# A change to a kernel

A Trainium2 kernel in raw Bass. Each change is traced through the code before it is run; then its result is given, and at the end why.

## The inputs

From the reference program:

~~~python
kernel_name = 'mk_adj_preln_d2_adj_r2_4b70e5'
_drawn_inputs = setup_inputs
def setup_inputs(seed: int=0):
    np.random.seed(seed)
    _w = jnp.asarray
    def _rec_inputs():
        import jax
        import jax.numpy as jnp
        _gk = jax.random.key(seed)
        x = -0.0002928 + 1 * jax.random.normal(jax.random.fold_in(_gk, 1), (4096, 256), jnp.float32)
        _a = jax.random.bernoulli(jax.random.fold_in(_gk, 2), 0.00390625, (4096, 4096))
        _a = jnp.logical_or(_a, jnp.swapaxes(_a, -1, -2))
        _a = jnp.logical_or(_a, jnp.eye(4096, dtype=bool))
        adj = _a
        return (x, adj)
    x, adj = _rec_inputs()
    def _L0_gnn_setup():
        import jax, jax.numpy as jnp
        import numpy as np
        N = 4096
        D_IN = 256
        D_HID = 512
        D_OUT = 256
        N_NEIGHS = 16
        key = jax.random.key(seed)
        k1, k2, k3 = jax.random.split(key, 3)
        x = jax.random.normal(k1, (N, D_IN), dtype=jnp.float32)
        rows = jnp.arange(N)[:, None]
        cols = (rows + 1 + jnp.arange(N_NEIGHS)[None, :]) % N
        fake_edge_mask = jnp.zeros((N, N), dtype=jnp.bool_).at[rows, cols].set(True)
        real_edge_mask = jnp.zeros((N, N), dtype=jnp.bool_)
        W1 = jax.random.normal(k2, (D_IN, D_HID), dtype=jnp.float32) * (1.0 / np.sqrt(D_IN))
        b1 = jnp.zeros((D_HID,), dtype=jnp.float32)
        W2 = jax.random.normal(k3, (D_HID, D_OUT), dtype=jnp.float32) * (1.0 / np.sqrt(D_HID))
        b2 = jnp.zeros((D_OUT,), dtype=jnp.float32)
        return {'x': x, 'real_edge_mask': real_edge_mask, 'fake_edge_mask': fake_edge_mask, 'W1': W1, 'b1': b1, 'W2': W2, 'b2': b2}
    _L0_gnn_all = _L0_gnn_setup()
    _L0_gnn_in = {k: v for k, v in _L0_gnn_all.items() if k in ('W1', 'b1', 'W2', 'b2')}
    del _L0_gnn_all
    def _L1_gnn_setup():
        import jax, jax.numpy as jnp
        import numpy as np
        N = 4096
        D = 256
        NEG = -1e+30
        key = jax.random.key(seed)
        ks = jax.random.split(key, 5)
        neuron_states = jax.random.normal(ks[0], (N, D), dtype=jnp.float32)
        adjacency = jax.random.bernoulli(ks[1], 0.05, (N, N))
        Wq = jax.random.normal(ks[2], (D, D), dtype=jnp.float32) / np.sqrt(D)
        Wk = jax.random.normal(ks[3], (D, D), dtype=jnp.float32) / np.sqrt(D)
        Wv = jax.random.normal(ks[4], (D, D), dtype=jnp.float32) / np.sqrt(D)
        return {'neuron_states': neuron_states, 'adjacency': adjacency, 'Wq': Wq, 'Wk': Wk, 'Wv': Wv}
    _L1_gnn_all = _L1_gnn_setup()
    _L1_gnn_in = {k: v for k, v in _L1_gnn_all.items() if k in ('Wq', 'Wk', 'Wv')}
    del _L1_gnn_all
    return {'x': x, 'adj': adj, 'L0_gnn_W1': _L0_gnn_in['W1'], 'L0_gnn_b1': _L0_gnn_in['b1'], 'L0_gnn_W2': _L0_gnn_in['W2'], 'L0_gnn_b2': _L0_gnn_in['b2'], 'L1_gnn_Wq': _L1_gnn_in['Wq'], 'L1_gnn_Wk': _L1_gnn_in['Wk'], 'L1_gnn_Wv': _L1_gnn_in['Wv']}
def setup_inputs(seed=0):
    import zlib
    import numpy as np
    out = dict(_drawn_inputs(seed))
    spreads = {'L0_gnn_b1': (0.0, 0.1), 'L0_gnn_b2': (0.0, 0.1)}
    factors = {}
    for name, (base, spread) in spreads.items():
        noise = np.random.default_rng([zlib.crc32(name.encode()), seed]).standard_normal(out[name].shape)
        drawn = base * np.exp(spread * noise) if base else spread * noise
        out[name] = jnp.asarray(drawn.astype(out[name].dtype))
    for name, factor in factors.items():
        out[name] = (out[name] * factor).astype(out[name].dtype)
    return out
~~~

## The kernel

This version passes the check below. Parts that the changes do not touch are left out, as marked.

~~~python
import math
from contextlib import ExitStack
import concourse.bass as bass
from concourse import mybir
F32, F16, U8 = mybir.dt.float32, mybir.dt.float16, mybir.dt.uint8
I32, U32 = mybir.dt.int32, mybir.dt.uint32
ALU, ACT, AX = mybir.AluOpType, mybir.ActivationFunctionType, mybir.AxisListType
P = 128
N, D, HID = 4096, 256, 512
CH = 512
NC = N // CH
KT = N // P
TC = CH // P
DH = D // P
HB = HID // P
GR = 4
GW = N // GR
NW = GW // 128
NEIGH = 16
PAIRS = N // 2
EPS = 1e-5
SCAN_AT = [2, 5, 7, 16]
TR_H2_AT = [20, 23]
EARLY = 2
FIRST_SCAN_AT = [12, 16, 22, 28]
H_SCALE = 2048.0
P_SCALE = 16384.0
NEG = -1.0e30
NEG_FLOOR = -5.0e29
TINY = 1e-30
ST_RING, X_RING, QK_RING = 8, 8, 2
AHEAD = 2
LAG = 5
V_W = D + 2
class Chain:
    def __init__(self, engine, sem, per):
        self.engine, self.sem, self.per = engine, sem, per
    def begin(self, chunk):
        self.chunk, self.n = chunk, 0
    def then(self, instruction):
        instruction.then_inc(self.sem, 1)
        self.n += 1
        self.engine.wait_ge(self.sem, self.chunk * self.per + self.n)
    def end(self):
        assert self.n == self.per, (self.n, self.per)
def build(nc, x, adj, w1, b1, w2, b2, wq, wk, wv, out):
    x2_dram = nc.dram_tensor("x2_scratch", (N, D), F32, kind="Internal").ap()
    h_dram = nc.dram_tensor("h_scratch", (N, 2 * D), F16, kind="Internal").ap()
    with ExitStack() as ctx:
        mem = Memory(nc, ctx)
        sync0, pool0, vector0, scalar0, tensor0 = layer0(nc, mem, x, adj, w1, b1, w2, b2, wq, wk, wv, h_dram, x2_dram)
        sync1, pool1, vector1, scalar1, tensor1 = layer1(nc, mem, adj, x2_dram, out)
        block = ctx.enter_context(nc.Block())
        @block.sync
        def _(sp):
            sync1(sp, sync0(sp))
        @block.gpsimd
        def _(pool):
            pool0(pool)
            pool1(pool)
        @block.vector
        def _(dve):
            vector1(dve, vector0(dve))
        @block.scalar
        def _(act):
            scalar1(act, scalar0(act))
        @block.tensor
        def _(pe):
            tensor1(pe, tensor0(pe))
class Memory:
    BIG, SMALL = 64 * 1024, 52 * 1024
    def __init__(self, nc, ctx):
        self.nc, self.ctx = nc, ctx
        self.h2t = self.sb("h2t", [P, DH, 2, N], F16)
        self.v_hi = self.sb("v_hi", [P, KT, V_W], F16)
        self.v_lo = self.sb("v_lo", [P, KT, D], F16)
        self.ident = self.sb("ident", [P, P], F32)
        self.ones = self.sb("ones", [P, P], F32)
        self.ident16 = self.sb("ident16", [P, P], F16)
        self.a_sp = self.sb("a_sp", [P, DH, 2, D], F16)
        self.exp_scale = self.sb("exp_scale", [P, 1], F32)
        self.wvt = self.sb("wvt", [P, DH, D], F32)
        self.big = self.sb("big", [P, self.BIG], U8)
        self.small = self.sb("small", [P, self.SMALL], U8)
        self.adj_pair = self.sb("adj_pair", [P, 2, N], U8)
        self.rows_a = self.sb("rows_a", [P, TC, D], F32)
        self.rows_b = self.sb("rows_b", [P, TC, D], F32)
        self.rows_c = self.sb("rows_c", [P, TC, D], F32)
        self.banks = ctx.enter_context(nc.psum_tensor("banks", [P, 8, CH], F32))
    def sb(self, name, shape, dt):
        return self.ctx.enter_context(self.nc.sbuf_tensor(name, shape, dt))
    def sem(self, name):
        return self.ctx.enter_context(self.nc.semaphore(name))
class Cut:
    def __init__(self, place):
        self.place, self.at = place, 0
    def __call__(self, shape, dt):
        size = {F32: 4, F16: 2, U8: 1, mybir.dt.int8: 1}[dt] * math.prod(shape)
        part = self.place[:, self.at:self.at + size].bitcast(dt)
        self.at += size
        names = "abcd"[:len(shape)]
        return part.rearrange(f"p ({' '.join(names)}) -> p {' '.join(names)}",
                              **dict(zip(names[1:], shape[1:]))) if len(shape) > 1 else part
def layer0(nc, mem, x, adj, w1, b1, w2, b2, wq, wk, wv, h_dram, x2_dram):
    sb, sem = mem.sb, mem.sem
    ident, ones, ident16 = mem.ident, mem.ones, mem.ident16
    h2t, v_hi, v_lo = mem.h2t, mem.v_hi, mem.v_lo
    a_sp, exp_scale, wvt = mem.a_sp, mem.exp_scale, mem.wvt
    cut = Cut(mem.big)
    h_j = cut([KT, 2, D], F16)
    adj_t = cut([NW, CH, 4], U8)
    adj_blk = cut([CH // 32, GW], U8)
    assert cut.at == mem.BIG
    cut = Cut(mem.small)
    st = cut([ST_RING, CH], F16)
    act_t = cut([HB, CH], F32)
    w1_sb = cut([DH, HID], F32)
    w2_sb = cut([HB, D], F32)
    cum = cut([2, PAIRS], F16)
    hid_t = cut([DH, CH], F32)
    h_nat = cut([TC, 2, D], F16)
    sign_out = cut([PAIRS], mybir.dt.int8)
    thr_diag = cut([TC, P], F32)
    thr_b = cut([CH], F32)
    h_16 = cut([2, D], F16)[0:NEIGH, :, :]
    fill_t = cut([CH], F16)[0:NEIGH, :]
    h2_st = cut([2, TC, D], F16)
    assert cut.at <= mem.SMALL
    adj_nat = mem.adj_pair
    x_in, x2_sb, h32 = mem.rows_a, mem.rows_b, mem.rows_c
    b1_sb = sb("b1_sb", [P, HB], F32)
    b2_b = sb("b2_b", [P, D], F32)
    sixteen_i = sb("sixteen_i", [P, P], F16)
    j_col = sb("j_col", [P, KT], F32)
    half_col = sb("half_col", [P, 2], F32)
    acc = sb("acc", [P, TC, 2], F32)
    thr = sb("thr", [P, 3, TC], F32)
    fill_na = sb("fill_na", [P, TC, NEIGH], F16)
    fill_run = sb("fill_run", [P, TC, NEIGH], F16)
    fill_need = sb("fill_need", [P, TC], F32)
    sixteen = sb("sixteen", [P, 1], F32)
    pool_pad = sb("pool_pad", [P, 1], F32)
    fill = sb("fill", [P, TC, NEIGH], F16)
    stats = sb("stats", [P, TC, 6], F32)
    mv = sb("mv", [P, TC, 2], F32)
    rs = sb("rs", [P, TC, 2], F32)
    var = sb("var", [P, TC], F32)
    wait_pad = sb("wait_pad", [P, 1], F32)
    std = sb("std", [P, TC], F32)
    inv = sb("inv", [P, TC, 2], F32)
    x_all = h2t[:, :, :, :].rearrange("p h s n -> p (h s n)").bitcast(F32).rearrange("p (k m) -> p k m", k=KT)
    scratch = v_lo[:, :, :].rearrange("p k m -> p (k m)").bitcast(F32)
    def part(at, width):
        return scratch[:, at * KT:(at + width) * KT].rearrange("p (t n) -> p t n", n=width)
    ln1_set = (part(0, 6), part(6, 2), part(8, 1)[:, :, 0], part(9, 1)[:, :, 0], part(10, 2), part(12, 2))
    ln2_set = (stats, mv, var[:, :], std[:, :], inv, rs)
    wq_sb, wk_sb, wv_sb, a_f = (act_t[:, i, :].rearrange("p (h d) -> p h d", h=DH) for i in range(4))
    b2_sb = hid_t[0:1, 0, 0:D]
    j_int = hid_t[:, 1, 0:KT].bitcast(I32)
    a_abs = sb("a_abs", [P, 4], F32)
    sc = sb("sc", [1, 4], F32)
    res_ps = mem.banks[:, 0:2, :]
    hid_ps = mem.banks[:, 2:4, :]
    mlp_ps = mem.banks[:, 4:6, :].rearrange("p b (t d) -> p (b t) d", d=D)
    thr_ps = mem.banks[:, 6, :]
    tr_ps = mem.banks[:, 7, :].bitcast(F16).rearrange("p (s n) -> p s n", s=2)
    a_ps = mem.banks[:, 2, :].rearrange("p (h d) -> p h d", h=DH)
    wvt_ps = mem.banks[:, 3, :].rearrange("p (h d) -> p h d", h=DH)
    m_ps = mem.banks[:, 4, 0:P + 1]
    b2_ps = mem.banks[:, 5, 0:D]
    w_loaded = sem("mlp_weights_loaded")
    x_loaded = [sem(f"x_loaded{i}") for i in range(2)]
    qkv_loaded, shared_consts, zeroed = sem("qkv_loaded"), sem("shared_consts"), sem("zeroed")
    a_copied = sem("a_copied")
    a_done, wvt_done, b2_done, row_done, bc_done = sem("a_done"), sem("wvt_done"), sem("b2_done"), sem("row_done"), sem("bc_done")
    max_ready, scale_ready, setup_chain, setup_done, b2_ready = sem("a_max_ready"), sem("scale_ready"), sem("setup_chain"), sem("setup_done"), sem("b2_ready")
    xin_biased = sem("xin_biased")
    consts = sem("l0_consts")
    pool_chain = sem("l0_pool_chain")
    h_scaled, h_hi_done, h_lo_done, h_stored = sem("h_scaled"), sem("h_hi_done"), sem("h_lo_done"), sem("h_stored")
    h_relu, h16_loaded, ln_ready = sem("h_relu"), sem("h16_loaded"), sem("ln_ready")
    ln1_chain, prep_chain, ln2_chain = sem("ln1_chain"), sem("prep_chain"), sem("ln2_chain")
    nat_loaded = [sem(f"nat_loaded{i}") for i in range(2)]
    blk_loaded, scanned, transposed, counted = sem("blk_loaded"), sem("scanned"), sem("transposed"), sem("counted")
    tile_read, diag_ready, need_ready = sem("tile_read"), sem("diag_ready"), sem("need_ready")
    thr_done, fill_tr_done, thr_copied, fill_copied = sem("thr_done"), sem("fill_tr_done"), sem("thr_copied"), sem("fill_copied")
    st_ready, st_used, hnat_loaded, res_done = sem("st_ready"), sem("st_used"), sem("hnat_loaded"), sem("res_done")
    hid_in_ready, hid_done, act_ready, mlp_done = sem("hid_in_ready"), sem("hid_done"), sem("act_ready"), sem("mlp_done")
    xin_loaded, x2_added, x2_stored = sem("xin_loaded"), sem("x2_added"), sem("x2_stored")
    std1_done, std2_done, var2_ready = sem("std1_done"), sem("std2_done"), sem("var2_ready")
    ln2_ready, h2_relu, h2_hi, h2_lo = sem("ln2_ready"), sem("h2_relu"), sem("h2_hi"), sem("h2_lo")
    h2_tr, h2_copied, v_stored = sem("h2_tr"), sem("h2_copied"), sem("v_stored")
    def rows(t, c):
        return t[bass.ds(c * CH, CH), :].rearrange("(t p) m -> p t m", p=P)
    def sync(sp):
        def load_nat(c, t):
            n = c * TC + t
            if not (isinstance(c, int) and n < 2):
                sp.wait_ge(scanned, n - 1)
                sp.wait_ge(tile_read, n - 1)
            sp.dma_start(adj_nat[:, t % 2, :], adj[bass.ds(c * CH + t * P, P), :]).then_inc(nat_loaded[t % 2], 16)
        def load_blk(c):
            if not (isinstance(c, int) and c == 0):
                sp.wait_ge(transposed, c)
            for g in range(GR):
                src = adj[bass.ds(c * CH, CH), g * GW:(g + 1) * GW].rearrange("(i c) m -> c i m", c=32)
                sp.dma_start(adj_blk[32 * g:32 * (g + 1), :, :], src).then_inc(blk_loaded, 16)
        load_nat(0, 0)
        load_nat(0, 1)
        HW = NW // 2
        def in_k_order(t, half, g, m):
            return t[g * GW + half * HW * P:g * GW + (half + 1) * HW * P, :]\
                .rearrange("(w r b) m -> r w (b m)", r=32, b=4)
        for half in range(2):
            for g in range(GR):
                sp.dma_start(x_all[32 * g:32 * (g + 1), 16 * half:16 * (half + 1), :]
                             .rearrange("p (w b) m -> p w (b m)", b=4), in_k_order(x, half, g, D))\
                    .then_inc(x_loaded[half], 16)
            if half == 0:
                load_nat(0, 2)
                load_nat(0, 3)
        load_blk(0)
        for dst, src in ((wq_sb, wq), (wk_sb, wk), (wv_sb, wv)):
            sp.dma_start(dst, src.rearrange("(o p) d -> p o d", p=P)).then_inc(qkv_loaded, 16)
        sp.dma_start(b1_sb[:, :], b1.rearrange("(o p) -> p o", p=P), allow_slow_non_contiguous=True).then_inc(w_loaded, 16)
        sp.dma_start(b2_sb, b2.rearrange("(a n) -> a n", a=1)).then_inc(w_loaded, 16)
        sp.dma_start(w1_sb, w1.rearrange("(o p) n -> p o n", p=P)).then_inc(w_loaded, 16)
        sp.dma_start(w2_sb, w2.rearrange("(o p) n -> p o n", p=P)).then_inc(w_loaded, 16)
        load_nat(1, 0)
        load_nat(1, 1)
        load_blk(1)
        def store_h(half):
            sp.wait_ge(h_hi_done, HW * (half + 1))
            sp.wait_ge(h_lo_done, HW * (half + 1))
            for g in range(GR):
                sp.dma_start(in_k_order(h_dram, half, g, 2 * D), h_j[32 * g:32 * (g + 1), 16 * half:16 * (half + 1), :, :]
                             .rearrange("p (w b) s m -> p w (b s m)", b=4)).then_inc(h_stored, 16)
# ... lines 238 to 262 left out
        def finish_rows(c):
            sp.wait_ge(x2_added, c + 1)
            sp.dma_start(rows(x2_dram, c), x2_sb[:, :, :]).then_inc(x2_stored, 16)
        def store_values(c):
            sp.wait_ge(h2_hi, c + 1)
            sp.wait_ge(h2_lo, c + 1)
            sp.dma_start(v_hi[:, bass.ds(c * TC, TC), 0:D], h2_st[:, 0, :, :]).then_inc(v_stored, 16)
            sp.dma_start(v_lo[:, bass.ds(c * TC, TC), :], h2_st[:, 1, :, :]).then_inc(v_stored, 16)
# ... lines 271 to 276 left out
        def adjacency_read():
            sp.wait_ge(scanned, TC * NC)
            sp.wait_ge(tile_read, TC * NC)
        def values_stored():
            store_values(NC - 1)
            sp.wait_ge(x2_stored, 16 * NC)
            sp.wait_ge(v_stored, 32 * NC)
# ... lines 284 to 305 left out
        def falses(c, t):
            pool.wait_ge(nat_loaded[t % 2], 16 * (c * 2 + t // 2 + 1))
            if t == 0 and not (isinstance(c, int) and c == 0):
                pool.wait_ge(diag_ready, c)
            if not (isinstance(c, int) and c == 0 and t == 0):
                pool.wait_ge(tile_read, TC * c + t)
            nc.gpsimd.tensor_tensor(pool_pad[:, :], sixteen[:, :], sixteen[:, :], ALU.subtract)
            nc.gpsimd.tensor_copy(fill_na[:, t, :], adj_nat[:, t % 2, 0:NEIGH]).then_inc(tile_read, 1)
        def need(c, t):
            pool.wait_ge(scanned, TC * c + t + 1)
            nc.gpsimd.tensor_tensor(fill_need[:, t:t + 1], sixteen[:, :], cum[:, t % 2, PAIRS - 1:PAIRS],
                                    ALU.subtract).then_inc(need_ready, 1)
        def ln2_low(c):
            pool.wait_ge(h2_hi, c + 1)
            if not (isinstance(c, int) and c == 0):
                pool.wait_ge(v_stored, 32 * c)
                pool.wait_ge(h2_tr, 2 * c)
            nc.gpsimd.tensor_tensor(h2_st[:, 1, :, :], h32[:, :, :], h2_st[:, 0, :, :], ALU.subtract)\
                .then_inc(h2_lo, 1)
        def bias_rows(c):
            pool.wait_ge(xin_loaded, 16 * (c + 1))
            for t in range(TC):
                nc.gpsimd.tensor_tensor(x_in[:, t, :], x_in[:, t, :], b2_b[:, :], ALU.add).then_inc(xin_biased, 1)
        def h_low(w):
            k = slice(4 * w, 4 * (w + 1))
            pool.wait_ge(h_hi_done, w + 1)
            nc.gpsimd.tensor_tensor(h_j[:, k, 1, :], x_all[:, k, :], h_j[:, k, 0, :], ALU.subtract)\
                .then_inc(h_lo_done, 1)
        def chunk(c, more=True):
            if more:
                for t in range(TC - 1):
                    falses(c + 1, t)
                    need(c + 1, t)
            bias_rows(c)
            if more:
                falses(c + 1, TC - 1)
            ln2_low(c - 1)
            if more:
                need(c + 1, TC - 1)
# ... lines 345 to 371 left out
        def row_stats(src, stats, tiles):
            for t in tiles:
                last = nc.vector.bn_stats(stats[:, t, :], src[:, t, :])
            return last
        def row_var(last, chain, ready, at, tiles):
            stats, mv, var = at[0:3]
            chain.then(last)
            nc.vector.memset(wait_pad[:, :], 0.0)
            for t in range(tiles):
                last = nc.vector.bn_aggr(mv[:, t, :], stats[:, t, :])
            chain.then(last)
            nc.vector.tensor_single_scalar(var, mv[:, :, 1], EPS, ALU.add).then_inc(ready, 1)
        def row_scale(chain, done, before, at):
            mv, var, std, inv, rs = at[1:]
            dve.wait_ge(done, before)
            chain.then(nc.vector.reciprocal(inv[:, :, 0], std))
            chain.then(nc.vector.tensor_tensor(inv[:, :, 1], inv[:, :, 0], inv[:, :, 0], ALU.mult))
            chain.then(nc.vector.scalar_tensor_tensor(inv[:, :, 1], inv[:, :, 1], -0.5 * H_SCALE, var,
                                                      ALU.mult, ALU.mult))
            chain.then(nc.vector.scalar_tensor_tensor(rs[:, :, 0], inv[:, :, 1], 1.5 * H_SCALE, inv[:, :, 0],
                                                      ALU.add, ALU.mult))
            return nc.vector.scalar_tensor_tensor(rs[:, :, 1], mv[:, :, 0], -1.0, rs[:, :, 0],
                                                  ALU.mult, ALU.mult)
        def scan_tile(c, t):
            n = c * TC + t
            dve.wait_ge(nat_loaded[t % 2], 16 * (c * 2 + t // 2 + 1))
            if not (isinstance(c, int) and n < 2):
                dve.wait_ge(counted, 2 * (n - 1))
                dve.wait_ge(need_ready, n - 1)
            pairs = adj_nat[:, t % 2, :].rearrange("p (n b) -> p n b", b=2)
            nc.vector.tensor_tensor_scan(cum[:, t % 2, :], pairs[:, :, 0], pairs[:, :, 1], 0.0,
                                         ALU.add, ALU.add).then_inc(scanned, 1)
        def transpose_chunk(c):
            dve.wait_ge(blk_loaded, 16 * GR * (c + 1))
            if not (isinstance(c, int) and c == 0):
                dve.wait_ge(st_ready, KT * c)
            src = adj_blk[:, :, :].bitcast(U32)
            dst = adj_t[:, :, :, :].rearrange("p w i b -> p (w i b)").bitcast(U32)\
                .rearrange("p (w i) -> p w i", w=NW)
            for i in range(CH // 32):
                last = nc.vector.transpose(dst[:, :, 32 * i:32 * (i + 1)],
                                           src[:, i, :].rearrange("p (w r) -> p w r", w=NW))
            last.then_inc(transposed, 1)
            dve.wait_ge(transposed, c + 1)
# ... lines 416 to 438 left out
        def select_tile(c, k):
            if not (isinstance(c, int) and c == 0 and k < ST_RING):
                dve.wait_ge(st_used, c * KT + k - ST_RING + 1)
            nc.vector.scalar_tensor_tensor(st[:, k % ST_RING, :], thr_b[:, :], j_col[:, k:k + 1],
                                           adj_t[:, k // 4, :, k % 4], ALU.is_ge, ALU.mult)\
                .then_inc(st_ready, 1)
        def ln2_stats(c):
            ln2.begin(c)
            dve.wait_ge(mlp_done, c + 1)
            dve.wait_ge(xin_biased, TC * (c + 1))
            if not (isinstance(c, int) and c == 0):
                dve.wait_ge(x2_stored, 16 * c)
            nc.vector.tensor_tensor(x2_sb[:, :, :], mlp_ps[:, :, :], x_in[:, :, :], ALU.add).then_inc(x2_added, 1)
            dve.wait_ge(x2_added, c + 1)
            if not (isinstance(c, int) and c == 0):
                dve.wait_ge(h2_relu, TC * c)
            row_var(row_stats(x2_sb, stats, range(TC)), ln2, var2_ready, ln2_set, TC)
        def ln2_scale(c):
            row_scale(ln2, std2_done, c + 1, ln2_set).then_inc(ln2_ready, 1)
            ln2.end()
# ... lines 459 to 485 left out
        def setup_max():
            dve.wait_ge(a_copied, 1)
            nc.vector.tensor_reduce(out=a_abs[:, 0:1], in_=a_f, axis=AX.XY, op=ALU.max,
                                    apply_absolute_value=True).then_inc(max_ready, 1)
        def setup_scale():
            dve.wait_ge(row_done, 1)
            setup.then(nc.vector.tensor_reduce(out=sc[0:1, 0:1], in_=m_ps[0:1, 0:P], axis=AX.X, op=ALU.max))
            setup.then(nc.vector.tensor_scalar(sc[0:1, 0:1], sc[0:1, 0:1], 2.0 ** -40, 1.0 / 128, ALU.max, ALU.mult))
            setup.then(nc.vector.reciprocal(sc[0:1, 1:2], sc[0:1, 0:1]))
            nc.vector.tensor_single_scalar(sc[0:1, 2:3].bitcast(U32), sc[0:1, 1:2].bitcast(U32), 0x7F800000,
                                           ALU.bitwise_and).then_inc(scale_ready, 1)
        def setup_split():
            dve.wait_ge(bc_done, 1)
            setup.then(nc.vector.tensor_copy(a_abs[:, 2:3], m_ps[:, P:P + 1]))
            setup.then(nc.vector.tensor_single_scalar(a_abs[:, 3:4], a_abs[:, 2:3], H_SCALE, ALU.mult))
            setup.then(nc.vector.reciprocal(exp_scale[:, :], a_abs[:, 3:4]))
            setup.then(nc.vector.tensor_scalar(a_sp[:, :, 0, :], a_f, a_abs[:, 2:3], None, ALU.mult))
            nc.vector.scalar_tensor_tensor(a_sp[:, :, 1, :], a_f, a_abs[:, 2:3], a_sp[:, :, 0, :],
                                           ALU.mult, ALU.subtract).then_inc(setup_done, 1)
            setup.end()
# ... lines 506 to 526 left out
        def relu_rows(src, done):
            for t in range(TC):
                nc.scalar.activation(h32[:, t, :], src[:, t, :], ACT.Relu, bias=rs[:, t, 1:2],
                                     scale=rs[:, t, 0:1]).then_inc(done, 1)
        def count_tile(c, t):
            act.wait_ge(scanned, c * TC + t + 1)
            if t == 0 and not (isinstance(c, int) and c == 0):
                act.wait_ge(diag_ready, c)
            for s in range(2):
                n = 2 * (c * TC + t) + s
                if not (isinstance(c, int) and n == 0):
                    act.wait_ge(counted, n)
                nc.scalar.activation(sign_out[:, :], cum[:, t % 2, :], ACT.Sign, bias=half_col[:, s:s + 1],
                                     scale=-1.0, accum_out=acc[:, t, s:s + 1]).then_inc(counted, 1)
        def copy_prep(c):
            act.wait_ge(thr_done, c + 1)
            nc.scalar.activation(thr_b[:, :], thr_ps[:, :], ACT.Copy).then_inc(thr_copied, 1)
            act.wait_ge(fill_tr_done, c + 1)
            nc.scalar.activation(fill_t[:, :], tr_ps[0:NEIGH, 0, :], ACT.Copy).then_inc(fill_copied, 1)
        def ln2_std(c):
            act.wait_ge(var2_ready, c + 1)
            nc.scalar.activation(std[:, :], var[:, :], ACT.Sqrt).then_inc(std2_done, 1)
        def ln2_rows(c):
            act.wait_ge(ln2_ready, c + 1)
            if not (isinstance(c, int) and c == 0):
                act.wait_ge(h2_lo, c)
            relu_rows(x2_sb, h2_relu)
            act.wait_ge(h2_relu, TC * (c + 1))
            if not (isinstance(c, int) and c == 0):
                act.wait_ge(v_stored, 32 * c)
                act.wait_ge(h2_tr, 2 * c)
            nc.scalar.activation(h2_st[:, 0, :, :], h32[:, :, :], ACT.Copy).then_inc(h2_hi, 1)
        def copy_h2t(c):
            for h in range(DH):
                act.wait_ge(h2_tr, DH * c + h + 1)
                nc.scalar.activation(h2t[:, h, :, bass.ds(c * CH, CH)], tr_ps[:, :, :], ACT.Copy)\
                    .then_inc(h2_copied, 1)
        def mlp_in(c):
            act.wait_ge(res_done, c + 1)
            if not (isinstance(c, int) and c == 0):
                act.wait_ge(hid_done, HB * c)
            nc.scalar.activation(hid_t[:, :, :], res_ps[:, :, :], ACT.Copy, scale=1.0 / (NEIGH * H_SCALE))\
                .then_inc(hid_in_ready, 1)
        def mlp_relu(c):
            for b in range(HB):
                act.wait_ge(hid_done, HB * c + b + 1)
                if b == 0 and not (isinstance(c, int) and c == 0):
                    act.wait_ge(mlp_done, c)
                nc.scalar.activation(act_t[:, b, :], hid_ps[:, b % 2, :], ACT.Relu, bias=b1_sb[:, b:b + 1])\
                    .then_inc(act_ready, 1)
# ... lines 577 to 638 left out
        def gather_tile(c, k):
            if isinstance(c, int) and c == 0 and k % 4 == 0:
                pe.wait_ge(h_lo_done, k // 4 + 1)
            pe.wait_ge(st_ready, c * KT + k + 1)
            for h in range(DH):
                for s in range(2):
                    last = nc.tensor.matmul(res_ps[:, h, :], h_j[:, k, s, h * P:(h + 1) * P],
                                            st[:, k % ST_RING, :], start=(k == 0 and s == 0), stop=False)
            last.then_inc(st_used, 1)
# ... lines 648 to 663 left out
        def mlp_up(c):
            if isinstance(c, int) and c == 0:
                pe.wait_ge(setup_done, 2)
            pe.wait_ge(hid_in_ready, c + 1)
            for b in range(HB):
                if not (isinstance(c, int) and c == 0 and b < 2):
                    pe.wait_ge(act_ready, HB * c + b - 1)
                for h in range(DH):
                    last = nc.tensor.matmul(hid_ps[:, b % 2, :], w1_sb[:, h, b * P:(b + 1) * P], hid_t[:, h, :],
                                            start=(h == 0), stop=(h == DH - 1))
                last.then_inc(hid_done, 1)
        def mlp_down(c):
            if not (isinstance(c, int) and c == 0):
                pe.wait_ge(x2_added, c)
            pe.wait_ge(act_ready, HB * (c + 1))
            for t in range(TC):
                for b in range(HB):
                    last = nc.tensor.matmul(mlp_ps[:, t, :], act_t[:, b, t * P:(t + 1) * P], w2_sb[:, b, :],
                                            start=(b == 0), stop=(b == HB - 1))
            last.then_inc(mlp_done, 1)
# ... lines 684 to 698 left out
        def last_chunk(c):
            return isinstance(c, int) and c == NC - 1
        def chunk(c):
            for k in range(EARLY, KT):
                gather_tile(c, k)
                if k in TR_H2_AT:
                    transpose_h2(c - 1, [TR_H2_AT.index(k)])
            gather_rest(c)
            prep_chunk(c + 1)
            mlp(c)
        def mlp(c):
            mlp_up(c)
            for k in range(EARLY):
                gather_tile(c + 1, k)
            mlp_down(c)
# ... lines 714 to 751 left out
        def h2_there():
            pe.wait_ge(h2_copied, DH * NC)
            pe.wait_ge(v_stored, 32 * NC)
        return (lambda: mlp_up(NC - 1)), (lambda: mlp_down(NC - 1)), (lambda: transpose_h2(NC - 1)), h2_there
    return sync, pool, vector, scalar, tensor
def layer1(nc, mem, adj, x2_dram, out):
# ... lines 758 to 761 left out
    KL = 4
# ... lines 763 to 785 left out
    TAIL_PS = [m_ps[1], m_ps[0]] + qk_ps
# ... lines 787 to 794 left out
    LOADS = KT // KL
    T_AT = [1, 7]
    TR_AT = [4, 8, 12, 16]
    PROJ_AT = [6, 10, 14, 18]
    LAST_TR_AT = [4, 11, 18, 25]
    LAST_PROJ_AT = [9, 16, 23, 30]
    def is0(c, n=0):
        return isinstance(c, int) and c <= n
    def sync(sp, finish):
        def load_adj(c, n, slot):
            if not (is0(c) and is0(n, 1)):
                sp.wait_ge(flipped, c * LOADS + n - 1)
            sp.dma_start(adj_m[:, slot, :, :], adj[bass.ds(n * (KL * P), KL * P), bass.ds(c * CH, CH)]
                         .rearrange("(k p) q -> p k q", p=P)).then_inc(adj_loaded[slot], 16)
        def load_chunk(c):
            with sp.Fori(0, LOADS // 2) as m:
                load_adj(c, m * 2, 0)
                load_adj(c, m * 2 + 1, 1)
        def load_x2(c):
            if not is0(c):
                sp.wait_ge(out_ready, TC * c)
            sp.dma_start(x2_in[:, :, :], x2_dram[bass.ds(c * CH, CH), :].rearrange("(t p) m -> p t m", p=P))\
                .then_inc(x2_loaded, 16)
        def store(c):
            sp.wait_ge(out_ready, TC * (c + 1))
            sp.dma_start(out[bass.ds(c * CH, CH), :].rearrange("(t p) m -> p t m", p=P), o_out[:, :, :])\
                .then_inc(out_stored, 16)
# ... lines 822 to 844 left out
        def low(c, k):
            slot = k % X_RING
            pool.wait_ge(p_hi_done, KT * c + k + 1)
            if not (is0(c) and k < X_RING):
                pool.wait_ge(pv_done, KT * c + k - X_RING + 1)
            nc.gpsimd.tensor_tensor(p_lo[:, slot, :], p_32[:, slot, :], p_hi[:, slot, :], ALU.subtract)\
                .then_inc(p_lo_done, 1)
# ... lines 852 to 856 left out
    def vector(dve, finish):
        rs_seq = Chain(dve, rs_chain, 1)
        def split_t(c, h):
            dve.wait_ge(t_rounded, DH * c + h + 1)
            nc.vector.tensor_tensor(t_next[:, h, 1, :], t_32[:, :], t_next[:, h, 0, :], ALU.subtract)\
                .then_inc(t_split, 1)
        def move_t(c):
            dve.wait_ge(t_split, DH * (c + 1))
            if not is0(c):
                dve.wait_ge(qk_done, KT * c)
            nc.vector.tensor_copy(t_q[:, :, :, :], t_next[:, :, :, :]).then_inc(t_moved, 1)
        def flip(c, n):
            dve.wait_ge(adj_loaded[n % 2], 16 * (LOADS // 2 * c + n // 2 + 1))
            if not (is0(c) and n < 2):
                dve.wait_ge(masked, KT * c + KL * (n - 1))
            nc.vector.tensor_single_scalar(
                not_adj[:, n % 2, :, :].rearrange("p k q -> p (k q)").bitcast(U32),
                adj_m[:, n % 2, :, :].rearrange("p k q -> p (k q)").bitcast(U32),
                0x01010101, ALU.bitwise_xor).then_inc(flipped, 1)
        def mask(c, k):
            if k % KL == 0:
                flip(c, k // KL)
                dve.wait_ge(flipped, LOADS * c + k // KL + 1)
            if not is0(c):
                dve.wait_ge(shifted, KT * (c - 1) + k + 1)
            dve.wait_ge(qk_done, KT * c + k + 1)
            nc.vector.scalar_tensor_tensor(s_all[:, k, :], not_adj[:, k // KL % 2, k % KL, :], NEG,
                                           qk_ps[k % QK_RING][:, :], ALU.mult, ALU.add).then_inc(masked, 1)
        def running_max(c, k):
            dve.wait_ge(masked, KT * c + k + 1)
            if not (is0(c) and k == 0):
                dve.wait_ge(maxed, KT * c + k)
            if k == 0:
                if not is0(c):
                    dve.wait_ge(max_tr, c)
                nc.vector.tensor_copy(s_max[:, :], s_all[:, 0, :]).then_inc(maxed, 1)
            else:
                nc.vector.tensor_tensor(s_max[:, :], s_max[:, :], s_all[:, k, :], ALU.max).then_inc(maxed, 1)
        def maxima(c):
            dve.wait_ge(max_tr, c + 1)
            nc.vector.tensor_reduce(out=max_col[:, :], in_=m_ps[0][:, :].rearrange("p (t k) -> p t k", t=TC),
                                    axis=AX.X, op=ALU.max).then_inc(max_red, 1)
            dve.wait_ge(max_red, 2 * c + 1)
            nc.vector.tensor_single_scalar(max_col[:, :], max_col[:, :], NEG_FLOOR, ALU.max).then_inc(max_red, 1)
            dve.wait_ge(max_red, 2 * c + 2)
            if not is0(c):
                dve.wait_ge(max_bc, c)
            for t in range(TC):
                nc.vector.tensor_scalar(max_diag[:, t, :], ident[:, :], max_col[:, t:t + 1], None, ALU.mult)\
                    .then_inc(max_dg, 1)
        def copy_max(c):
            dve.wait_ge(max_bc, c + 1)
            if not is0(c):
                dve.wait_ge(shifted, KT * c)
            nc.vector.tensor_copy(max_b[:, :], m_ps[0][:, :]).then_inc(max_ready, 1)
            dve.wait_ge(max_ready, c + 1)
        def shift(c, k):
            if not (is0(c) and k < X_RING):
                dve.wait_ge(p_lo_done, KT * c + k - X_RING + 1)
                dve.wait_ge(p_hi_done, KT * c + k - X_RING + 1)
            nc.vector.tensor_tensor(p_32[:, k % X_RING, :], s_all[:, k, :], max_b[:, :], ALU.subtract)\
                .then_inc(shifted, 1)
        def sums(c):
            dve.wait_ge(pv_done, KT * (c + 1))
            if not is0(c):
                dve.wait_ge(o_ready, TC * c)
            rs_seq.begin(c)
            for t in range(TC):
                last = nc.vector.tensor_single_scalar(r_sum[:, t, 0:1], pv_ps[t][:, D:D + 1], TINY, ALU.max)
            rs_seq.then(last)
            nc.vector.reciprocal(r_sum[:, :, 1], r_sum[:, :, 0]).then_inc(rs_ready, 1)
            rs_seq.end()
        def add_x2(c, t, bank=m_ps[1]):
            dve.wait_ge(proj_done, TC * c + t + 1)
            if t == 0:
                dve.wait_ge(x2_loaded, 16 * (c + 1))
                if not is0(c):
                    dve.wait_ge(out_stored, 16 * c)
            nc.vector.tensor_tensor(o_out[:, t, :], bank[:, D:2 * D], x2_in[:, t, :], ALU.add)\
                .then_inc(out_ready, 1)
        def chunk(c, first=False, more=True, more2=True):
            for k in range(AHEAD):
                shift(c, k)
            for k in range(KT):
                if more:
                    mask(c + 1, k)
                if k + AHEAD < KT:
                    shift(c, k + AHEAD)
                if more:
                    running_max(c + 1, k)
# ... lines 947 to 984 left out
        def round_t(c, h):
            act.wait_ge(t_done, DH * c + h + 1)
            if not (is0(c) and h == 0):
                act.wait_ge(t_split, DH * c + h)
            nc.scalar.activation(t_32[:, :], m_ps[0][:, :], ACT.Copy, scale=1.0 / H_SCALE)\
                .then_inc(t_copied, 1)
            act.wait_ge(t_copied, DH * c + h + 1)
            if not is0(c) and h == 0:
                act.wait_ge(t_moved, c)
            nc.scalar.activation(t_next[:, h, 0, :], t_32[:, :], ACT.Copy).then_inc(t_rounded, 1)
        def exps(c, k):
            act.wait_ge(shifted, KT * c + k + 1)
            slot = k % X_RING
            nc.scalar.activation(p_32[:, slot, :], p_32[:, slot, :], ACT.Exp, bias=exp_bias[:, :],
                                 scale=exp_scale[:, :])\
                .then_inc(exped, 1)
            act.wait_ge(exped, KT * c + k + 1)
            if not (is0(c) and k < X_RING):
                act.wait_ge(pv_done, KT * c + k - X_RING + 1)
            nc.scalar.activation(p_hi[:, slot, :], p_32[:, slot, :], ACT.Copy)\
                .then_inc(p_hi_done, 1)
        def evacuate(c):
            act.wait_ge(rs_ready, c + 1)
            if not is0(c):
                act.wait_ge(o_tr, TC * c)
            for t in range(TC):
                nc.scalar.activation(o_n[:, t, :], pv_ps[t][:, 0:D], ACT.Copy, scale=r_sum[:, t, 1:2])\
                    .then_inc(o_ready, 1)
        def copy_ot(c, t, bank=m_ps[1]):
            act.wait_ge(o_tr, TC * c + t + 1)
            if bank is m_ps[1] and not (is0(c) and t == 0):
                act.wait_ge(proj_done, TC * c + t)
            nc.scalar.activation(o_t[:, t, :, :], bank[:, 0:D].rearrange("p (h q) -> p h q", h=DH), ACT.Copy)\
                .then_inc(o_copied, 1)
        def chunk(c, first=False, more=True, more2=True):
            tr_at = TR_AT if more else LAST_TR_AT
            for k in range(KT):
                exps(c, k)
                if not first and k == 0:
                    evacuate(c - 1)
                if more2 and k - 1 in T_AT:
                    round_t(c + 2, T_AT.index(k - 1))
                if not first and k - 1 in tr_at:
                    copy_ot(c - 1, tr_at.index(k - 1))
# ... lines 1029 to 1046 left out
    def tensor(pe, finish):
        def t_product(c, h):
            if not (is0(c) and h == 0):
                pe.wait_ge(t_copied, DH * c + h)
            if not is0(c, 1):
                pe.wait_ge(max_ready, c - 1)
            n = 0
            for o in range(DH):
                for s, u in ((0, 0), (0, 1), (1, 0)):
                    last = nc.tensor.matmul(m_ps[0][:, :], a_sp[:, o, s, h * P:(h + 1) * P],
                                            h2t[:, o, u, bass.ds(c * CH, CH)], start=(n == 0), stop=(n == 5))
                    n += 1
            last.then_inc(t_done, 1)
        def scores(c, k):
            if k == 0:
                pe.wait_ge(t_moved, c + 1)
            if not (is0(c) and k < QK_RING):
                pe.wait_ge(masked, KT * c + k - QK_RING + 1)
            n = 0
            for h in range(DH):
                for s, u in ((0, 0), (0, 1), (1, 0)):
                    last = nc.tensor.matmul(qk_ps[k % QK_RING][:, :], h2t[:, h, s, k * P:(k + 1) * P],
                                            t_q[:, h, u, :], start=(n == 0), stop=(n == 5))
                    n += 1
            last.then_inc(qk_done, 1)
# ... lines 1072 to 1085 left out
        def transpose_max(c):
            pe.wait_ge(maxed, KT * (c + 1))
            if not (isinstance(c, int) and c == NC - 1):
                pe.wait_ge(t_copied, DH * (c + 2))
            for t in range(TC):
                last = nc.tensor.transpose(m_ps[0][:, t * P:(t + 1) * P], s_max[:, t * P:(t + 1) * P], ident[:, :])
            last.then_inc(max_tr, 1)
        def spread_max(c):
            pe.wait_ge(max_dg, TC * (c + 1))
            for t in range(TC):
                last = nc.tensor.matmul(m_ps[0][:, t * P:(t + 1) * P], ones[:, :], max_diag[:, t, :],
                                        start=True, stop=True)
            last.then_inc(max_bc, 1)
        def transpose_o(c, t, bank=m_ps[1]):
            pe.wait_ge(o_ready, TC * c + t + 1)
            if bank is m_ps[1] and not (is0(c) and t == 0):
                pe.wait_ge(out_ready, TC * c + t)
            for h in range(DH):
                last = nc.tensor.transpose(bank[:, h * P:(h + 1) * P], o_n[:, t, h * P:(h + 1) * P], ident[:, :])
            last.then_inc(o_tr, 1)
        def project(c, t, bank=m_ps[1]):
            pe.wait_ge(o_copied, TC * c + t + 1)
            for h in range(DH):
                last = nc.tensor.matmul(bank[:, D:2 * D], o_t[:, t, h, :], wvt[:, h, :],
                                        start=(h == 0), stop=(h == DH - 1))
            last.then_inc(proj_done, 1)
        def chunk(c, first=False, more=True, more2=True):
            for k in range(KT):
                if more and not (first and k < 2):
                    scores(c + 1, k)
                if more2 and k in T_AT:
                    t_product(c + 2, T_AT.index(k))
                if k >= LAG:
                    values(c, k - LAG)
                tr_at, proj_at = (TR_AT, PROJ_AT) if more else (LAST_TR_AT, LAST_PROJ_AT)
                if not first and k in tr_at:
                    transpose_o(c - 1, tr_at.index(k))
                if not first and k in proj_at:
                    project(c - 1, proj_at.index(k))
            for k in range(KT - LAG, KT):
                if more and k == KT - LAG + 1:
                    transpose_max(c + 1)
                if more and k == KT - LAG + 3:
                    spread_max(c + 1)
                values(c, k)
# ... lines 1131 to 1158 left out
_INS = ["x", "adj", "L0_gnn_W1", "L0_gnn_b1", "L0_gnn_W2", "L0_gnn_b2", "L1_gnn_Wq", "L1_gnn_Wk", "L1_gnn_Wv"]
def kernel(**inputs):
# ... lines 1161 to 1166 left out
    for name in _INS:
# ... lines 1168 to 1171 left out
        args.append(nc.dram_tensor(f"in_{name}", a.shape, _mybir.dt.from_np(a.dtype), kind="ExternalInput").ap())
    out = nc.dram_tensor("out_x", (4096, 256), _mybir.dt.float32, kind="ExternalOutput").ap()
# ... lines 1174 to 1178 left out
~~~

## The check

Each version is built for the chip and then run in the instruction-level simulator with its race detector on. The run must end, and the outputs must be finite and agree with the reference within bounds. A version can fail by a data race, a semaphore race, a deadlock, NaN or inf, wrong values, a read of memory that it has not written, or a refusal by the build. The simulator fills memory that was never written with NaN and refuses most reads of bytes that still belong to an earlier tile. The race detector takes semaphore waits and drains, with what follows from them, as order. Queue order serves between TensorE's matmuls and transposes, except in the row-tile case below; on another engine it does not order a compute instruction's write after an earlier compute instruction's read, whatever the distance. It also counts as data races, when nothing orders them, two engines on one PSUM bank and 32-partition quadrant, reads included; two matmuls from different row tiles of one tiling mode into one bank and quadrant; and two Pool instructions in which different Q7 cores both read or both write the same 16 partitions, the cores being counted from each operand's start partition. A wait on an engine's compute instruction covers its earlier compute instructions. Most reads of SBUF or PSUM bytes last written under another tensor's name are refused, padding included.

## Change 1, to the kernel above

~~~diff
--- before.py
+++ after.py
@@ -30,7 +30,7 @@
 TINY = 1e-30
 ST_RING, X_RING, QK_RING = 8, 8, 2
 AHEAD = 2
-LAG = 5
+LAG = 3
 V_W = D + 2
 class Chain:
     def __init__(self, engine, sem, per):
~~~

### Trace

1. The diff has one hunk: `LAG = 5` becomes `LAG = 3`. In the printed code the constant is used only in layer 1's tensor `chunk`: `if k >= LAG: values(c, k - LAG)`, the tail `for k in range(KT - LAG, KT)`, and the two tail conditions `k == KT - LAG + 1` and `k == KT - LAG + 3`. Touched through these: the order of `values`, `transpose_max`, `spread_max`; bank `m_ps[0]`; the semaphores `max_tr`, `max_bc`, `pv_done`. No shape and no buffer changes.

2. Does every `values` trip still happen? KT = N // P = 32. In the main loop k = 3..31 gives `values(c, 0)` to `values(c, 28)`. A middle trip, k = 16, gives `values(c, 13)`. The tail `range(29, 32)` gives 29, 30 and 31. All 32 appear once and in order, so the `pv_done` total that `sums` waits for, `KT * (c + 1)`, is still met by this order. The coverage closes.

3. Does running `values` two tiles earlier expose unfinished p tiles? The body of `values` is left out, so its own waits are not visible. The producers are visible: `exps` increments `p_hi_done`, and `low` increments `p_lo_done`. At main trip k the PE queue has issued `scores(c + 1, k)`, which waits `masked >= KT * (c + 1) + k - 1`.

4. Could the shorter lag form a wait cycle there? On DVE, `mask(c + 1, k)` is followed by `shift(c, k + AHEAD)`, with AHEAD = 2. For PE at k = 16, `values(c, 13)` needs tile 13 exponentiated. Its shift was issued after `mask(c + 1, 11)`, which needs `qk_done` for score 11, earlier in the PE queue. ScalarE's tile 13 sits behind `evacuate`, `round_t` and `copy_ot` from earlier trips. The case k = 4 fits as well: `values(c, 1)` needs shift 1, issued before the DVE loop. For `round_t(c + 2, 0)` at ScalarE trip 2, `t_product(c + 2, 0)` is already issued at PE trip 1, ahead of `values(c, 0)` at trip 3. `copy_ot` at ScalarE trip 5 needs `transpose_o`, which follows `values(c, 1)` at PE trip 4, and tile 1 precedes trip 5. No cycle is seen in the printed main loop.

5. Which tail trips carry the maximum work? With the former value the tail was k = 27..31, `transpose_max` at 28 and `spread_max` at 30. With 3, the tail is k = 29, 30, 31. The first condition becomes `k == 30`, which is reached: `transpose_max(c + 1)` is issued before `values(c, 30)`.

6. Is the second condition reached? `KT - LAG + 3` is 32 - 3 + 3 = 32, and the last value of `range(29, 32)` is 31. So `spread_max(c + 1)` is never called in `chunk`, in any trip, whatever `first`, `more2` or the kind of `c`. Its matmuls into `m_ps[0]` and its `last.then_inc(max_bc, 1)` go with it.

7. Who needs that increment? DVE's `copy_max(c)` opens with `dve.wait_ge(max_bc, c + 1)`. For chunk 0 the transpose and spread belong to the prologue, whose lines are left out; the tail of `chunk(0)` was the printed place that spread chunk 1. Before it, `maxima(1)` can finish: `max_tr` reaches 2 from step 5, `max_dg` reaches 8, and its wait `max_bc >= 1` is the prologue's. Then `copy_max(1)` waits for `max_bc >= 2`.

8. Might a left-out line supply it? With LAG at 5 the tail already issued one spread per chunk; a second increment per chunk in unseen code would have made the `c + 1` counts run ahead. Nothing in those lines depends visibly on the trip being missed. The placement of `copy_max` calls in DVE's `chunk` is also left out, but `shift(c, k)` subtracts `max_b`, which only `copy_max` fills in the printed code.

9. What does the PE do meanwhile? In chunk 1, `t_product(3, 0)` at k = 1 waits `max_ready >= 2`, and `max_ready` is incremented only by `copy_max`. DVE is held on `max_bc`, PE on `max_ready`; shifts of chunk 1 do not issue, so ScalarE's `exps(1, 0)` waits on `shifted >= 33` and Pool's `low(1, 0)` on `p_hi_done >= 33`. All stop.

10. Could a race be met before this? The stop precedes any `copy_max(1)` read of `m_ps[0]`. The next PE write to that bank, `t_product(3, 0)`, is behind the unmet `max_ready` wait. `transpose_max(1)` retains its waits `maxed >= 64` and `t_copied >= 6`. These accesses close.

11. Weighing: the missing `spread_max` is certain on every schedule and leaves `max_bc` one short for chunk 1. The moved `values` show no fault in the printed lines. The forecast is a hang in layer 1, with DVE waiting for `max_bc >= 2`.

Verdict before the run: it deadlocks (chance of passing: 2 in 100).

### Result

The version deadlocked.

~~~text
DeadlockException: Deadlock detected!
simulate(): machine quiescent with 6 timeline(s) still parked — deadlock:
  The program has branches, so an instruction said to be still to come may never run.
  Core 0: DVE is stuck at I-2064 (EventSemaphore, just before kernel.py:911): max_bc (Sem179) is 1 and must be >= 2. Everything found on this core that adds to it has run; PE I-5414 (Matmult, kernel.py:1096) is the last in program order.
  Core 0: PL is stuck at I-669 (RegisterAlu, just before kernel.py:850): p_hi_done (Sem183) is 32 and must be >= 33. ACT I-3625 (Activation, kernel.py:1004) would add 1, but comes 2 instructions after I-3620, where ACT is stuck; 95 more instructions would add to it.
  Core 0: ACT is stuck at I-3620 (Activation, kernel.py:998): shifted (Sem181) is 32 and must be >= 33. DVE I-2078 (TensorTensor, kernel.py:917) would add 1, but comes 6 instructions after I-2064, where DVE is stuck; 95 more instructions would add to it.
  Core 0: SP is stuck at I-8120 (FusedRegOps, just before kernel.py:807): flipped (Sem167) is 16 and must be >= 17. DVE I-2098 (TensorScalarPtr, kernel.py:872) would add 1, but comes 12 instructions after I-2064, where DVE is stuck; 15 more instructions would add to it.
  Core 0: PE is stuck at I-8164 (FusedRegOps, just before kernel.py:1056): max_ready (Sem180) is 1 and must be >= 2. DVE I-2065 (TensorCopy, kernel.py:911) would add 1, but comes 1 instruction after I-2064, where DVE is stuck; 2 more instructions would add to it.
~~~

## Trying a fix

Steps 6 and 7 found this: the omitted `spread_max(c + 1)` leaves `max_bc` at 1, so DVE stops at `copy_max`'s wait for 2. PE's `max_ready` wait follows. The spread must move to trip 31, the only tail trip after `transpose_max`; `LAG = 3` stays.

~~~diff
--- before.py
+++ after.py
@@ -1126,5 +1126,5 @@
                 if more and k == KT - LAG + 1:
                     transpose_max(c + 1)
-                if more and k == KT - LAG + 3:
+                if more and k == KT - LAG + 2:
                     spread_max(c + 1)
                 values(c, k)
~~~

`KT - LAG + 2` is 31, which the tail reaches, so `max_bc` rises once per chunk again. `spread_max` still waits for all diagonals, and `values(c, 31)` still follows it, so DVE meets the same order of maximum and `pv_done`. The remaining risk is a left-out line that counts on the former lag, in the prologue, in `values` or in the last chunk; later chunks have not yet run with the shorter lag. Chance of passing: 92 in 100.

The patched version passed the check.

The pass confirms that the spread at trip 31 cures the fault with `LAG = 3` kept, though the patched version was not run on a chip. No order is added. One `values` call, not two, now separates transpose and spread. "must move to trip 31" is too strong: trip 31 is the only tail trip later than that of `transpose_max`, but within trip 30 the code tests for the spread after it has issued the transpose, so an offset of 1 would also issue them in that order. That placement was not run. No other printed condition needs mending.

## Why change 1 failed

The deciding rule comes from the code: the tail starts at `KT - LAG` and ends at `KT - 1`, so a condition at a fixed offset of 3 needs `LAG` of at least 4. The former value of 5 met it. A chip would hang too, since the increment is absent from the program; the Trainium skill's page on debugging hangs names unsatisfiable semaphore waits as a usual cause.

The trace in hindsight. The forecast was right. Step 6 decided it, and steps 7 and 9 followed it to the waits that were reported for DVE, PE, ScalarE and Pool. Steps 3, 4, 7 and 8 rested partly on left-out lines: the body of `values`, the prologue, and where DVE calls `copy_max`. The message settles the doubt of step 8, since nothing further adds to `max_bc`. Whether `values` at a lag of 3 is otherwise sound was open after the failing run; the patched version keeps that lag through every chunk and passes, which bears out steps 3 and 4.

To carry over. When a constant sets both a loop's range and conditions at fixed offsets inside it, check that each offset still falls within the trip count, and for any trip lost, find the semaphore waits that its increments fed.
